# A change to a kernel

A Trainium2 kernel in Tile for eight cores. Each change is traced through the code before it is run; then its result is given, and at the end why.

## The inputs

From the reference program:

~~~python
kernel_name = 'mk_early_fusion_d1_tok_img768_r4_190a8d'
~~~

The reference program's inputs, by name, type and shape, before any split over the cores:

~~~text
x: bfloat16 [32, 3, 96, 96]
txt: bfloat16 [32, 128, 192]
L0_tok_W: bfloat16 [192, 768]
L0_tok_b: bfloat16 [192]
L0_tok_cls_tok: bfloat16 [1, 1, 192]
L0_tok_pos_emb: bfloat16 [1, 37, 192]
L0_attn_W_qkv: bfloat16 [192, 4608]
L0_attn_b_qkv: bfloat16 [4608]
L0_attn_W_proj: bfloat16 [1536, 192]
L0_attn_b_proj: bfloat16 [192]
L0_ffn_gate_w: bfloat16 [8, 192]
L0_ffn_w13: bfloat16 [8, 1024, 192]
L0_ffn_w2: bfloat16 [8, 192, 512]
L0_ffn_norm_w: bfloat16 [8, 192]
~~~

## The kernel

This version passes the check below.

~~~python
import contextlib
import ml_dtypes
import numpy as np
import concourse.bass as bass
import concourse.tile as tile
from concourse import mybir
F32 = mybir.dt.float32
F16 = mybir.dt.float16
BF16 = mybir.dt.bfloat16
AF = mybir.ActivationFunctionType
ALU = mybir.AluOpType
AX = mybir.AxisListType
PSUM = bass.MemoryType.PSUM
DRAM = bass.MemoryType.DRAM
D = 192
T = 165
NI = 37
NX = 128
CAP = 1650.0
ROWS = 8 * T
RSC = float(1.0 / np.sqrt(np.float32(192.0)))
HOLD = 4
def input_shard_spec():
    c8 = ("core_a", "core_b", "hbm")
    return {
        "x": (c8, None, None, None),
        "txt": (c8, None, None),
        "L0_ffn_w13": (c8, None, None),
        "L0_ffn_w2": (c8, None, None),
        "L0_ffn_norm_w": (c8, None),
    }
def kernel(tc, ins, outs):
    nc = tc.nc
    out = outs[0]
    groups = [list(range(8))]
    k = np.arange(128)[:, None]
    m = np.arange(128)[None, :]
    one = np.ones((128, 128))
    selm = np.zeros((128, 4 * NI))
    for c in range(4 * NI):
        selm[c % NI, c] = 1.0
        selm[NI if c % NI == 0 else NI + 1, c] = 1.0
    pmv = np.tile(np.concatenate([np.ones(8), np.zeros(8)])[None, :], (128, 1))
    cst_np = np.concatenate([k == m, k < m, one, (k < NI) * one, (k < 2 * NI) * one, (m >= NI) * one, (m >= 2 * NI) * one,
                             selm, pmv], axis=1).astype(np.float16)
    NCST = cst_np.shape[1]
    cst_d = nc.inline_tensor(cst_np, name="cst16")
    idb_d = nc.inline_tensor(np.eye(128).astype(ml_dtypes.bfloat16), name="cstid")
    with contextlib.ExitStack() as st:
        sm = st.enter_context(tc.tile_pool(name="small", bufs=4))
        cp = st.enter_context(tc.tile_pool(name="const", bufs=1))
        dr = st.enter_context(tc.tile_pool(name="dram", bufs=1, space=DRAM))
        pbig = st.enter_context(tc.tile_pool(name="pbig", bufs=3, space=PSUM))
        pe_ = st.enter_context(tc.tile_pool(name="pe", bufs=2, space=PSUM))
        stw = st.enter_context(contextlib.ExitStack())
        w1 = stw.enter_context(tc.tile_pool(name="work1", bufs=1))
        wk = stw.enter_context(tc.tile_pool(name="work", bufs=2))
        stp = stw.enter_context(contextlib.ExitStack())
        pro = stp.enter_context(tc.tile_pool(name="pro", bufs=1, side="right"))
        def big():
            return pbig.tile([128, 1024], F32, name="big")
        warm = cp.tile([128, 512], BF16, name="warm")
        nc.vector.memset(warm[:], 0.0)
        idb = cp.tile([128, 128], BF16, name="idb")
        nc.sync.dma_start(out=idb[:], in_=idb_d[:, :])
        xs = pro.tile([96, 12, 96], BF16, name="w13d")
        nc.scalar.dma_start(out=xs[:], in_=ins["x"].rearrange("b c y w -> y (b c) w"))
        tokw = pro.tile([128, 1536], BF16, name="w13s")[0:96, :].rearrange("p (i f) -> p i f", i=2)
        nc.sync.dma_start(out=tokw, in_=ins["L0_tok_W"].rearrange("(i e) f -> e i f", e=96))
        txt = pro.tile([NX, 4, D], BF16, name="txt")
        nc.scalar.dma_start(out=txt[:], in_=ins["txt"].rearrange("b t d -> t b d"))
        W = ins["L0_attn_W_qkv"]
        bq = ins["L0_attn_b_qkv"][:].unsqueeze(0)
        wA = [w1.tile([128, 1536], BF16, name=f"wA{c}") for c in range(3)]
        wB = [w1.tile([128, 1536], BF16, name=f"wB{c}") for c in range(3)]
        def wload(c):
            s_ = slice(c * 1536, (c + 1) * 1536)
            nc.sync.dma_start(out=wB[c][0:64, :], in_=W[128:192, s_])
            nc.sync.dma_start(out=wA[c][:], in_=W[0:128, s_])
            nc.gpsimd.dma_start(out=wB[c][127:128, :], in_=bq[:, s_])
        tab = pro.tile([NI + 2, D], BF16, name="tab")
        nc.sync.dma_start(out=tab[0:NI, :], in_=ins["L0_tok_pos_emb"][0])
        nc.scalar.dma_start(out=tab[NI:NI + 1, :], in_=ins["L0_tok_cls_tok"][0])
        nc.scalar.dma_start(out=tab[NI + 1:NI + 2, :], in_=ins["L0_tok_b"][:].unsqueeze(0))
        cst = cp.tile([128, NCST], F16, name="cst")
        nc.sync.dma_start(out=cst[:], in_=cst_d[:, :])
        wload(2)
        wload(0)
        wload(1)
        bproj = w1.tile([128, D], BF16, name="bproj")
        nc.sync.dma_start(out=bproj[:], in_=ins["L0_attn_b_proj"][:].unsqueeze(0).to_broadcast([128, D]))
        w2s = pro.tile([96, 2, 512], BF16, name="w2s")
        nc.sync.dma_start(out=w2s[:], in_=ins["L0_ffn_w2"][0].rearrange("(a p) h -> p a h", p=96))
        nwa = pro.tile([128, 2], BF16, name="nwa")
        nw = ins["L0_ffn_norm_w"][0].unsqueeze(1)
        nc.gpsimd.dma_start(out=nwa[:, 0:1], in_=nw[0:128, :])
        nc.gpsimd.dma_start(out=nwa[0:64, 1:2], in_=nw[128:192, :])
        nc.gpsimd.dma_start(out=nwa[64:128, 1:2], in_=nw[128:192, :])
        gate8 = pro.tile([8, D], BF16, name="gate8")
        nc.gpsimd.dma_start(out=gate8[:], in_=ins["L0_ffn_gate_w"][:, :])
        mhalf = cp.tile([128, 4], F32, name="mhalf")
        nc.vector.memset(mhalf[:], -0.5)
        ebase = cp.tile([128, 4], F32, name="ebase")
        nc.vector.memset(ebase[:], float(np.e))
        pT = w1.tile([96, 2368], BF16, name="pT")[0:48, :].rearrange("p (a b) -> p a b", a=16)
        nc.vector.memset(pT[:, :, 0:4 * NI:NI], 0.0)
        mv1 = cp.tile([128, 6, 2], F32, name="mv1")
        nc.vector.memset(mv1[:], 1.0)
        mv2 = cp.tile([128, 6, 2], F32, name="mv2")
        nc.vector.memset(mv2[:], 1.0)
        a16s = []
        for i in range(2):
            t_ = w1.tile([83, 4, 166], F16, name=f"a16_{i}")
            nc.vector.memset(t_[:, :, 165:166], 0.0)
            a16s.append(t_)
        zT = [cp.tile([128, 3, n_], F16, name=f"zT{n_}") for n_ in (512, 256)]
        nc.gpsimd.memset(zT[0][:, :, 495:512], 0.0)
        nc.gpsimd.memset(zT[1][:, :, 165:256], 0.0)
        idn = cst[:, 0:128]
        selb = pro.tile([NI + 2, 4 * NI], BF16, name="selb")
        nc.vector.tensor_copy(selb[:], cst[0:NI + 2, 896:896 + 4 * NI])
        def cm_(i, rows, cols):
            return cst[0:rows, i * 128:i * 128 + cols]
        ntok = [NX] * 4 + [3 * NI, NI]
        st.enter_context(tc.manual_schedule(engines={mybir.EngineType.PE, mybir.EngineType.Activation, mybir.EngineType.DVE}))
        wps = big()
        for _ in range(11):
            nc.tensor.matmul(wps[:, 0:512], warm[:, 0:128], warm[:], start=True, stop=True)
        tr = pro.tile([96, 2, 16, 3, 16], BF16, name="ew1")
        wt = w1.tile([96, 16, D], BF16, name="wp")[0:48]
        xr = pro.tile([96, 4, 6, 48], BF16, name="ew0")
        for b in range(4):
            nc.vector.tensor_copy(xr[:, b].rearrange("y g (c p) -> y g c p", c=3), xs[:, 3 * b:3 * b + 3, :].rearrange("y c (g p) -> y g c p", g=6))
        for i in range(2):
            nc.vector.tensor_copy(tr[:, i], tokw[:, i, :].rearrange("e (c py px) -> e py c px", c=3, py=16))
        def xflip(b, eng):
            pp = pe_.tile([48, 6, 96], BF16, name="pE")
            for gx in range(6):
                nc.tensor.transpose(pp[:, gx, :], xr[:, b, gx, :], idb[0:96, 0:96])
            o0 = b * NI + 1
            eng(pT[:, :, o0:o0 + 36].rearrange("p py (gy gx) -> p py gy gx", gx=6),
                pp[:].rearrange("p gx (gy py) -> p py gy gx", py=16))
        xflip(0, nc.scalar.copy)
        xflip(1, nc.vector.tensor_copy)
        xflip(2, nc.scalar.copy)
        for i in range(2):
            pp = pbig.tile([48, 16, 128], BF16, name="big")
            for py in range(16):
                nc.tensor.transpose(pp[:, py, 0:96], tr[:, i, py].rearrange("e c px -> e (c px)"), idb[0:96, 0:96])
            nc.vector.tensor_copy(wt[:, 0:8, i * 96:(i + 1) * 96], pp[:, 0:8, 0:96])
            nc.scalar.copy(wt[:, 8:16, i * 96:(i + 1) * 96], pp[:, 8:16, 0:96])
        hsrc = [txt[:, b, :] for b in range(4)] + [None, None]
        def tokens(i):
            nt = ntok[4 + i]
            c0 = 3 * NI * i
            po = big()
            for c in range(16):
                nc.tensor.matmul(po[0:nt, 0:D], pT[:, c, c0:c0 + nt], wt[:, c, :], start=(c == 0), stop=False)
            nc.tensor.matmul(po[0:nt, 0:D], selb[:, c0:c0 + nt], tab[:], start=False, stop=True)
            h_ = pro.tile([128, D], F32, name=f"himg{i}")
            nc.scalar.copy(h_[0:nt, :], po[0:nt, 0:D])
            hsrc[4 + i] = h_
        def stats(h, nt, mv):
            bs = sm.tile([128, 6], F32, name="bs")
            nc.vector.bn_stats(bs[0:nt, :], h[0:nt, :])
            nc.vector.bn_aggr(mv[0:nt, :], bs[0:nt, :])
        def rsq(dst, src):
            t_ = sm.tile([128, 4], F32, name="lnt")
            n_ = dst.shape[1]
            nc.gpsimd.tensor_scalar(t_[:, 0:n_], src, 1e-5, None, op0=ALU.add)
            nc.gpsimd.tensor_tensor(dst, t_[:, 0:n_], mhalf[:, 0:n_], op=ALU.pow)
        def hilo(v32, nt, hl):
            nc.scalar.activation(hl[0:nt, 0:192], v32[0:nt, :], AF.Identity)
            nc.vector.tensor_sub(hl[0:nt, 192:256], v32[0:nt, 128:192], hl[0:nt, 128:192])
            nc.vector.tensor_sub(hl[0:nt, 256:384], v32[0:nt, 0:128], hl[0:nt, 0:128])
        def transp(hl, nt):
            pp = pbig.tile([128, 3, 128], F16, name="big")
            for c in range(3):
                nc.tensor.transpose(pp[:, c, 0:nt], hl[0:nt, c * 128:(c + 1) * 128], cm_(0, nt, nt))
            return pp
        hnT = [w1.tile([128, 3, T], F16, name=f"hnT{b}") for b in range(4)]
        hnI = w1.tile([128, 2, 4 * NI], F16, name="hnI")
        hres = [None] * 6
        hls = {}
        def ln1a(i):
            nt = ntok[i]
            h = hsrc[i]
            hn = wk.tile([128, D], F32, name="hn")
            nc.vector.tensor_scalar(hn[0:nt, :], h[0:nt, :], mv1[0:nt, i, 0:1], rs1[i][0:nt, :], op0=ALU.subtract, op1=ALU.mult)
            hl = wk.tile([128, 384], F16, name="hl")
            hilo(hn, nt, hl)
            nc.vector.memset(hl[0:nt, 255:256], 1.0)
            hls[i] = hl
        def ln1b(i):
            nt = ntok[i]
            pp = transp(hls[i], nt)
            if i < 4:
                nc.scalar.copy(hnT[i][:, :, NI:T], pp[:, :, 0:nt])
            else:
                c0 = (i - 4) * 3 * NI
                nc.scalar.copy(hnI[:, :, c0:c0 + nt], pp[:, 0:2, 0:nt])
                for bl in range(nt // NI):
                    nc.vector.tensor_copy(hnT[(i - 4) * 3 + bl][:, :, 0:NI], pp[:, :, bl * NI:(bl + 1) * NI])
        def residual(i):
            nt = ntok[i]
            hr = cp.tile([128, D], F32, name=f"hres{i}")
            nc.gpsimd.tensor_tensor(hr[0:nt, :], hsrc[i][0:nt, :], bproj[0:nt, :], op=ALU.add)
            hres[i] = hr
        rs1t = cp.tile([128, 6], F32, name="rs1t")
        rs1 = [rs1t[:, i:i + 1] for i in range(6)]
        wp = w1.tile([96, 16, D], BF16, name="wp")
        nc.sync.dma_start(out=wp[:], in_=ins["L0_attn_W_proj"].rearrange("(a p) d -> p a d", p=96))
        w13s = pro.tile([128, 8, D], BF16, name="w13s")
        nc.sync.dma_start(out=w13s[:], in_=ins["L0_ffn_w13"][0].rearrange("(a p) d -> p a d", p=128))
        wpair = [None] * 2
        def dup(c):
            nc.vector.tensor_copy(wB[c][64:127, :], wB[c][0:63, :])
            if c < 2:
                wpair[c] = []
                for i, w_ in enumerate((wA[c], wB[c])):
                    t_ = w1.tile([128, 4, 2, 64], BF16, name=f"wbp{c}{i}")
                    nc.vector.tensor_copy(t_[:].rearrange("p s g d -> p g s d"),
                                          w_[:].rearrange("p (g s d) -> p g s d", g=2, s=4)[:, :, :, 128:192])
                    wpair[c].append(t_)
        vd = [dr.tile([T, 1536], F16, name=f"vd{b}") for b in range(4)]
        vsbs = {}
        def vproj(i, hfs=(0, 1)):
            nt = ntok[i]
            if hfs[0] == 0:
                vsbs[i] = w1.tile([128, 1536], F16, name="vsb")
            vsb = vsbs[i]
            for hf in hfs:
                pv = big()
                for c in range(2):
                    for kt in range(2):
                        lw = hnI[:, kt, (i - 4) * 3 * NI:(i - 4) * 3 * NI + nt] if i >= 4 else hnT[i][:, kt, NI:T]
                        c0 = (hf * 2 + c) * 384
                        nc.tensor.matmul(pv[0:nt, c * 512:c * 512 + 384], lw, (wA, wB)[kt][2][:, c0:c0 + 384], start=(kt == 0), stop=(kt == 1))
                eng = nc.scalar.copy if hf else nc.vector.tensor_copy
                eng(vsb[0:nt, hf * 768:(hf + 1) * 768].rearrange("p (a b) -> p a b", a=2),
                    pv[0:nt, :].rearrange("p (a b) -> p a b", a=2)[:, :, 0:384])
            if hfs[-1] == 0:
                return
            if i < 4:
                nc.sync.dma_start(out=vd[i][NI:T, :], in_=vsb[0:nt, :])
            else:
                for bl in range(nt // NI):
                    nc.sync.dma_start(out=vd[(i - 4) * 3 + bl][0:NI, :], in_=vsb[bl * NI:(bl + 1) * NI, :])
        vt = [None] * 4
        def vload(b):
            rows = vd[b][:].rearrange("t (s d) -> (t s) d", d=D).rearrange("(h r) d -> r h d", r=T)
            v0 = wk.tile([83, 8, D], F16, name="v0")
            v1 = wk.tile([82, 8, D], F16, name="v1")
            nc.sync.dma_start(out=v0[:], in_=rows[0:83])
            nc.sync.dma_start(out=v1[:], in_=rows[83:165])
            vt[b] = (v0, v1)
        def v4(ap, g):
            return ap.rearrange("p (t s) -> p t s", s=8)[:, :, g * 4:g * 4 + 4]
        def qkproj(b, res):
            rhs_h = [hnT[b][:, kt, :] for kt in range(3)]
            qa = [wk.tile([128, ROWS], F16, name=f"qa{i}") for i in range(2)]
            qb = wk.tile([128, ROWS], F16, name="qb")
            ka = [wk.tile([128, ROWS], F16, name=f"ka{i}") for i in range(2)]
            kb = wk.tile([128, ROWS], F16, name="kb")
            res.extend([(qa[0], ka[0]), (qa[0], ka[1]), (qa[1], ka[0]), (qb, kb)])
            pend = []
            def flush():
                for f_ in pend:
                    f_()
                pend.clear()
            def lo_op(out_, pin, hi_):
                pend.append(lambda: nc.vector.tensor_sub(out_, pin, hi_))
            def chunk_a(which, g):
                dst = (qa, ka)[which]
                wk3 = (wA[which], wB[which], wA[which])
                ps = big()
                p4 = ps[:].rearrange("p (s t) -> p s t", s=4)
                for s4 in range(4):
                    c0 = (g * 4 + s4) * D
                    for kt in range(3):
                        nc.tensor.matmul(p4[:, s4, 0:T], wk3[kt][:, c0:c0 + 128], rhs_h[kt], start=(kt == 0), stop=(kt == 2))
                pin = p4[:, :, 0:T].rearrange("p s t -> p t s")
                nc.scalar.activation(v4(dst[0][:], g), pin, AF.Identity)
                flush()
                lo_op(v4(dst[1][:], g), pin, v4(dst[0][:], g))
            def chunk_b(which):
                ps = big()
                p4 = ps[:].rearrange("p (s t) -> p s t", s=4)
                for s4 in range(4):
                    for kt in range(3):
                        lw = wpair[which][kt % 2][:, s4].rearrange("p g d -> p (g d)")
                        nc.tensor.matmul(p4[:, s4, 0:T], lw, rhs_h[kt], start=(kt == 0), stop=(kt == 2))
                hi = (qb, kb)[which]
                flush()
                for g in range(2):
                    pin = p4[g * 64:(g + 1) * 64, :, 0:T].rearrange("p s t -> p t s")
                    (nc.vector.tensor_copy if which and g else nc.scalar.copy)(v4(hi[0:64, :], g), pin)
                    if which == 0:
                        lo_op(v4(qb[64:128, :], g), pin, v4(hi[0:64, :], g))
                if which == 1:
                    nc.gpsimd.tensor_copy(kb[64:128, :], kb[0:64, :])
            chunk_b(1)
            yield
            chunk_a(1, 0)
            yield
            chunk_a(1, 1)
            yield
            chunk_b(0)
            yield
            chunk_a(0, 0)
            yield
            chunk_a(0, 1)
            yield
            flush()
        oT = [None] * 4
        oI = w1.tile([96, 2, 3, 8 * NI], F16, name="oI")
        last_exp = [None]
        class Unit:
            def __init__(self, b, hp, pairs):
                self.b, self.hp, self.pairs = b, hp, pairs
                self.a16 = a16s[hp % 2]
                self.nm = sm.tile([83, 4], F32, name="nm")
                self.ss = sm.tile([83, 4], F32, name="ss")
            def energy(self, ih):
                h = self.hp * 2 + ih
                nm, a16 = self.nm, self.a16
                pE = pe_.tile([83, 2, T], F32, name="pE")
                for j in range(2):
                    q0 = h * T + j * 82
                    for n_, (q_, k_) in enumerate(self.pairs):
                        nc.tensor.matmul(pE[:, j, :], q_[:, q0:q0 + 83], k_[:, h * T:(h + 1) * T], start=(n_ == 0), stop=(n_ == 3))
                nc.vector.tensor_reduce(nm[:, 2 * ih:2 * ih + 2], pE[:], axis=AX.X, op=ALU.max, negate=True)
                for j in range(2):
                    u = 2 * ih + j
                    nc.scalar.activation(a16[:, u, 0:T], pE[:, j, :], AF.Exp, bias=nm[:, u:u + 1], accum_out=self.ss[:, u:u + 1])
            def diag(self):
                rr = sm.tile([83, 4], F32, name="rr")
                nc.vector.reciprocal(rr[:], self.ss[:])
                self.dg = wk.tile([83, 4, 83], F16, name="dg")
                nc.vector.tensor_tensor(self.dg[:], cm_(0, 83, 83).unsqueeze(1).to_broadcast([83, 4, 83]), rr[:].unsqueeze(2).to_broadcast([83, 4, 83]), op=ALU.mult)
            def flip(self):
                pA = big()[0:83, :].rearrange("p (k c) -> p k c", k=2)
                for kt in range(2):
                    for u in range(4):
                        c0 = (u // 2) * T + (u % 2) * 82
                        nc.tensor.matmul(pA[:, kt, c0:c0 + 83], self.a16[:, u, kt * 83:kt * 83 + 83], self.dg[:, u, :], start=True, stop=True)
                self.at = wk.tile([83, 2, 2 * T], F16, name="at")
                nc.scalar.activation(self.at[:], pA[:, :, 0:2 * T], AF.Copy, scale=RSC)
            def av(self):
                b, hp = self.b, self.hp
                pO = big()[0:96, :].rearrange("p (k c) -> p k c", k=2)
                for dh in range(2):
                    for ih in range(2):
                        for kt in range(2):
                            kk = 83 - kt
                            nc.tensor.matmul(pO[:, dh, ih * T:(ih + 1) * T], vt[b][kt][:, hp * 2 + ih, dh * 96:(dh + 1) * 96],
                                             self.at[0:kk, kt, ih * T:(ih + 1) * T], start=(kt == 0), stop=(kt == 1))
                nc.vector.tensor_copy(oT[b][:, :, hp * 2 * T:(hp * 2 + 2) * T], pO[:, :, 0:2 * T])
                if hp == 0 and b < 3:
                    nc.gpsimd.tensor_copy(oI[:, :, b, :], oT[b][:, :, 0:8 * NI])
        slot = {0: 0, 1: 1, 2: 2, 4: 3, 3: 4, 5: 5}
        def proj(i):
            nt = ntok[i]
            pP = big()
            n_ = 0
            for s in range(8):
                for dh in range(2):
                    if i < 4:
                        lw = oT[i][:, dh].rearrange("p (t s) -> p t s", s=8)[:, NI:T, s]
                    elif i == 4:
                        lw = oI[:, dh].rearrange("p b (t s) -> p (b t) s", s=8)[:, :, s]
                    else:
                        lw = oT[3][:, dh].rearrange("p (t s) -> p t s", s=8)[:, 0:NI, s]
                    nc.tensor.matmul(pP[0:nt, 0:D], lw, wp[:, s * 2 + dh, :], start=(n_ == 0), stop=(n_ == 15))
                    n_ += 1
            nc.vector.tensor_add(hres[i][0:nt, :], pP[0:nt, 0:D], hres[i][0:nt, :])
            stats(hres[i], nt, mv2[:, slot[i], :])
        ealls = [cp.tile([128, 8, n_], F16, name=f"eall{n}") for n, n_ in enumerate((1024, 1024, 768))]
        gT = cp.tile([128, 2, 8], BF16, name="gT")
        def experts():
            nwf = pro.tile([128, 2], F32, name="nwf")
            nc.vector.tensor_copy(nwf[:], nwa[:])
            ews = [pro.tile([128, n_], F16, name=f"ew{n}") for n, n_ in enumerate((1024, 1024, 768))]
            for a in range(2):
                ppa = pbig.tile([128, 4, 128], BF16, name="big")
                for c in range(4):
                    nc.tensor.transpose(ppa[:, c, :], w13s[:, a * 4 + c, 0:128], idb[:])
                nc.scalar.activation(ews[0][:, a * 512:(a + 1) * 512], ppa[:].rearrange("p a b -> p (a b)"), AF.Copy, scale=nwf[:, 0:1])
                yield
            pw2 = pbig.tile([128, 4, D], BF16, name="big")
            for j in range(4):
                for a in range(2):
                    nc.tensor.transpose(pw2[:, j, a * 96:(a + 1) * 96], w2s[:, a, j * 128:(j + 1) * 128], idb[0:96, 0:96])
            nc.vector.tensor_copy(ews[2][:], pw2[:].rearrange("p a b -> p (a b)"))
            yield
            w13d = pro.tile([128, 8, 2, 64], BF16, name="w13d")
            for r in range(2):
                nc.gpsimd.tensor_copy(w13d[:, :, r, :], w13s[:, :, 128:192])
            for a in range(2):
                ppb = pbig.tile([128, 4, 128], BF16, name="big")
                for c in range(4):
                    nc.tensor.transpose(ppb[:, c, :], w13d[:, a * 4 + c, :, :].rearrange("p a b -> p (a b)"), idb[:])
                nc.scalar.activation(ews[1][:, a * 512:(a + 1) * 512], ppb[:].rearrange("p a b -> p (a b)"), AF.Copy, scale=nwf[:, 1:2])
                yield
            yield
            for n in (0, 2, 1):
                with tc.collective(replica_groups=groups, shared_outs=[ealls[n][:]], sems=1) as cc:
                    (rs_,) = cc.sems
                    cc.remote_dma_broadcast_einops(ealls[n][:], ews[n][:], remote_sem=rs_, repeat="R p f -> S p R f")
                    cc.wait_inc(rs_, 16, acquire=[ealls[n][:]])
            g8 = pro.tile([8, 2, 128], BF16, name="g8")
            nc.vector.tensor_copy(g8[:, 0, :], gate8[:, 0:128])
            nc.vector.tensor_copy(g8[:, 1, 0:64], gate8[:, 128:192])
            nc.vector.tensor_copy(g8[:, 1, 64:128], gate8[:, 128:192])
            pg = pbig.tile([128, 2, 8], BF16, name="big")
            for a in range(2):
                nc.tensor.transpose(pg[:, a, :], g8[:, a, :], idb[0:8, 0:8])
            nc.vector.tensor_copy(gT[:], pg[:])
        lsc = cp.tile([128, 6], F32, name="lsc")
        zhl = [None] * 6
        sel = cp.tile([128, 6, 8], F16, name="sel")
        wgt = cp.tile([128, 6, 8], F32, name="wgt")
        tiles_of = [(0, 1, 2, 4), (3, 5)]
        def gating(g):
            tl = tiles_of[g]
            n_ = len(tl)
            s0 = slot[tl[0]]
            sl = slice(s0, s0 + n_)
            var = mv2[:, sl, 1]
            rstd = sm.tile([128, 4], F32, name="rstd2")[:, 0:n_]
            q = sm.tile([128, 4, 4], F32, name="q4")
            q0, q1, q2, q3 = (q[:, c, 0:n_] for c in range(4))
            G = nc.gpsimd
            G.tensor_scalar(q3, var, 1e-5, None, op0=ALU.add)
            G.tensor_tensor(rstd, q3, mhalf[:, 0:n_], op=ALU.pow)
            G.tensor_tensor(q0, rstd, rstd, op=ALU.mult)
            G.tensor_tensor(q0, q0, var, op=ALU.mult)
            G.tensor_scalar(q1, q0, 4.0, 1e-6, op0=ALU.mult, op1=ALU.add)
            G.tensor_tensor(q2, q1, mhalf[:, 0:n_], op=ALU.pow)
            yield
            yield
            yield
            zsc = sm.tile([128, 4], F32, name="zsc")
            nc.vector.scalar_tensor_tensor(zsc[:, 0:n_], q2, 2.0, rstd, op0=ALU.mult, op1=ALU.mult)
            nc.vector.scalar_tensor_tensor(lsc[:, sl], q1, 0.5, q2, op0=ALU.mult, op1=ALU.mult)
            for a in range(n_):
                i = tl[a]
                nt = ntok[i]
                z = wk.tile([128, D], F32, name="hn")
                nc.vector.tensor_scalar(z[0:nt, :], hres[i][0:nt, :], mv2[0:nt, s0 + a, 0:1], zsc[0:nt, a:a + 1], op0=ALU.subtract, op1=ALU.mult)
                zhl[i] = cp.tile([128, 384], F16, name=f"zhl{i}")
                hilo(z, nt, zhl[i])
                if a % 2:
                    yield
            if g == 1:
                yield
            for a in range(n_):
                i = tl[a]
                nt = ntok[i]
                pp = transp(zhl[i], nt)
                nc.scalar.copy(zT[g][:, :, a * 128:a * 128 + nt], pp[:, :, 0:nt])
                if a % 2:
                    yield
            if g == 1:
                yield
            pl = big()
            for a in range(n_):
                for kt in range(3):
                    nc.tensor.matmul(pl[:, a * 8:a * 8 + 8], zT[g][:, kt, a * 128:(a + 1) * 128], gT[:, kt % 2, :], start=(kt == 0), stop=(kt == 2))
            yield
            def bc(ap):
                return ap.to_broadcast([128, n_, 8])
            lg = sm.tile([128, 4, 8], F32, name="lg")[:, 0:n_, :]
            nc.vector.tensor_tensor(lg, pl[:, 0:8 * n_].rearrange("p (a e) -> p a e", e=8), bc(lsc[:, sl].unsqueeze(2)), op=ALU.mult)
            m8 = sm.tile([128, 4, 8], F32, name="m8")
            for a in range(n_):
                nc.vector.max(m8[:, a, :], lg[:, a, :])
            nc.vector.tensor_tensor(sel[:, sl, :], lg, bc(m8[:, 0:n_, 1:2]), op=ALU.is_ge)
            dd = sm.tile([128, 4], F32, name="dd")[:, 0:n_]
            nc.vector.tensor_tensor(dd, m8[:, 0:n_, 1], m8[:, 0:n_, 0], op=ALU.subtract)
            ex = sm.tile([128, 4], F32, name="ex")[:, 0:n_]
            if g == 0:
                nc.scalar.activation(ex, dd, AF.Exp)
                last_exp[0] = nc.cur_bb.bb.instructions[-1]
            else:
                nc.gpsimd.tensor_tensor(ex, ebase[:, 0:n_], dd, op=ALU.pow)
            yield
            if g == 1:
                yield
                counts()
                yield
                positions()
                yield
            is1 = sm.tile([128, 4, 8], F32, name="is1")[:, 0:n_, :]
            nc.vector.tensor_tensor(is1, lg, bc(m8[:, 0:n_, 0:1]), op=ALU.is_ge)
            w1_ = sm.tile([128, 4], F32, name="w1")[:, 0:n_]
            w2_ = sm.tile([128, 4], F32, name="w2")[:, 0:n_]
            nc.vector.tensor_scalar(w1_, ex, 1.0, None, op0=ALU.add)
            nc.vector.reciprocal(w1_, w1_)
            nc.vector.tensor_tensor(w2_, w1_, ex, op=ALU.mult)
            nc.vector.tensor_tensor(w1_, w1_, w2_, op=ALU.subtract)
            nc.vector.tensor_tensor(is1, is1, bc(w1_.unsqueeze(2)), op=ALU.mult)
            wg = wgt[:, sl, :]
            nc.vector.tensor_tensor(wg, sel[:, sl, :], bc(w2_.unsqueeze(2)), op=ALU.mult)
            nc.vector.tensor_tensor(wg, wg, is1, op=ALU.add)
            yield
        order = [0, 1, 2, 4, 3, 5]
        cnt = cp.tile([128, 8], F32, name="cnt")
        call = cp.tile([128, 8, 8], F32, name="call")
        posl = cp.tile([128, 6, 8], F32, name="posl")
        msk = cp.tile([128, 8], F32, name="msk")
        cw = cp.tile([128, 6, 8], F32, name="cw")
        pid = nc.vector.partition_id()
        nc.vector.tensor_copy(msk[:], cst[:, bass.ds(NCST - 8 - pid, 8)])
        def counts():
            pc = big()
            for n_, i in enumerate(order):
                nc.tensor.matmul(pc[:, 0:8], cm_(2, ntok[i], 128), sel[0:ntok[i], slot[i], :], start=(n_ == 0), stop=(n_ == 5))
            nc.vector.tensor_copy(cnt[:], pc[:, 0:8])
            with tc.collective(replica_groups=groups, shared_outs=[call[:]], sems=1) as cc:
                (rs_,) = cc.sems
                cc.remote_dma_broadcast_einops(call[:], cnt[:], remote_sem=rs_, repeat="R p f -> S p R f")
                cc.wait_inc(rs_, 16, acquire=[call[:]])
        def positions():
            pl_ = big()
            for i in order:
                if i < 3:
                    terms = [(2, b2) for b2 in range(i)] + [(1, i), ((3, 4, 2)[i], 4)]
                elif i == 4:
                    terms = [(5, 0), (6, 1), (1, 4)]
                elif i == 3:
                    terms = [(2, 0), (2, 1), (2, 2), (2, 4), (2, 5), (1, 3)]
                else:
                    terms = [(2, 0), (2, 1), (2, 2), (2, 4), (1, 5)]
                sl = slot[i] * 8
                for n_, (ci, src) in enumerate(terms):
                    kk = ntok[src]
                    nc.tensor.matmul(pl_[:, sl:sl + 8], cm_(ci, kk, 128), sel[0:kk, slot[src], :], start=(n_ == 0), stop=(n_ == len(terms) - 1))
            nc.vector.tensor_copy(posl[:], pl_[:, 0:48].rearrange("p (a e) -> p a e", e=8))
        def combine_weights():
            cmk = cp.tile([128, 8, 8], F32, name="cmk")
            nc.vector.tensor_mul(cmk[:], call[:], msk[:].unsqueeze(2).to_broadcast([128, 8, 8]))
            off = cp.tile([128, 8], F32, name="off")
            nc.vector.tensor_reduce(off[:], cmk[:].rearrange("p r e -> p e r"), axis=AX.X, op=ALU.add)
            nc.vector.tensor_tensor(posl[:], posl[:], off[:].unsqueeze(1).to_broadcast([128, 6, 8]), op=ALU.add)
            nc.vector.scalar_tensor_tensor(cw[:], posl[:], CAP, wgt[:], op0=ALU.is_lt, op1=ALU.mult)
            sx = cp.tile([128, 6], F32, name="sx")
            nc.vector.tensor_reduce(sx[:], cw[:], axis=AX.X, op=ALU.add)
            nc.vector.tensor_tensor(sx[:], sx[:], lsc[:], op=ALU.mult)
            for i in order:
                nt = ntok[i]
                nc.vector.scalar_tensor_tensor(hres[i][0:nt, :], zhl[i][0:nt, 0:192], sx[0:nt, slot[i]:slot[i] + 1], hres[i][0:nt, :], op0=ALU.mult, op1=ALU.add)
        def step(*gens):
            for g_ in gens:
                next(g_, None)
        dup(2)
        stats(hsrc[0], 128, mv1[:, 0, :])
        rsq(rs1t[:, 0:1], mv1[:, 0:1, 1])
        for i in range(1, 4):
            stats(hsrc[i], 128, mv1[:, i, :])
        rsq(rs1t[:, 1:4], mv1[:, 1:4, 1])
        ln1a(0)
        tokens(0)
        stats(hsrc[4], ntok[4], mv1[:, 4, :])
        rsq(rs1t[:, 4:5], mv1[:, 4:5, 1])
        ln1b(0)
        vproj(0)
        dup(0)
        ln1a(4)
        dup(1)
        ln1b(4)
        allpairs = [[], [], [], []]
        for _ in qkproj(0, allpairs[0]):
            pass
        ln1a(1)
        vproj(4)
        vload(0)
        ln1b(1)
        xflip(3, nc.scalar.copy)
        ex_ = experts()
        gate0 = gating(0)
        gate1 = gating(1)
        prev = None
        for b in range(4):
            oT[b] = wk.tile([96, 2, ROWS], F16, name="oT")
            nq = qkproj(b + 1, allpairs[b + 1]) if b < 3 else None
            for hp in range(4):
                un = Unit(b, hp, allpairs[b])
                un.energy(0)
                if b < 3:
                    if hp == 0:
                        vproj(b + 1, (0,))
                    else:
                        step(nq)
                if prev is not None:
                    prev.flip()
                if b == 3:
                    step(gate0) if hp else None
                un.energy(1)
                if b < 3:
                    if hp == 0:
                        residual(b)
                        vproj(b + 1, (1,))
                        vload(b + 1) if b < 2 else None
                    else:
                        step(nq)
                elif hp:
                    step(gate0)
                un.diag()
                if prev is not None:
                    prev.av()
                if b == 3:
                    if hp == 0:
                        residual(4)
                        residual(3)
                        residual(5)
                        proj(2)
                        proj(4)
                    step(gate0)
                elif hp == 1 and b > 0:
                    proj(b - 1)
                if b == 0:
                    if hp == 1:
                        tokens(1)
                    elif hp == 2:
                        stats(hsrc[5], NI, mv1[:, 5, :])
                        rsq(rs1t[:, 5:6], mv1[:, 5:6, 1])
                        ln1a(2)
                    elif hp == 3:
                        ln1b(2)
                if b == 1:
                    if hp == 2:
                        ln1a(3)
                        ln1a(5)
                    elif hp == 3:
                        ln1b(3)
                        ln1b(5)
                if (b == 0 and hp > 0) or b == 1:
                    step(ex_)
                if b == 2 and hp == 1:
                    vproj(5)
                    vload(3)
                prev = un
            if nq is not None:
                for _ in nq:
                    pass
        step(ex_)
        stp.close()
        fp = st.enter_context(tc.tile_pool(name="ffn", bufs=2, side="right", reuse_waits="tile"))
        f1 = st.enter_context(tc.tile_pool(name="ffn1", bufs=1, side="right", reuse_waits="tile"))
        ov = out.rearrange("(r b) t d -> b t r d", b=4)
        mines = []
        held_ops = []
        def accumulate(g, e, a0, src):
            tl = tiles_of[g]
            for a in (a0, a0 + 1):
                i = tl[a]
                nt = ntok[i]
                dst = hres[i][0:nt, :] if e < 7 else mines[g][0:nt, a, :]
                nc.vector.scalar_tensor_tensor(dst, src[0:nt, a - a0, :], cw[0:nt, slot[i], e:e + 1], hres[i][0:nt, :], op0=ALU.mult, op1=ALU.add)
        def gu_step(g, e, j, act):
            N = (495, 165)[g]
            ps = big()
            for gu in range(2):
                for kt in range(2):
                    c0 = gu * 512 + j * 128
                    nc.tensor.matmul(ps[:, gu * 512:gu * 512 + N], ealls[kt][:, e, c0:c0 + 128], zT[g][:, kt, 0:N], start=(kt == 0), stop=(kt == 1))
            sg = fp.tile([128, N], F16, name="sg")
            nc.scalar.activation(sg[:], ps[:, 0:N], AF.Silu)
            nc.vector.tensor_mul(act[:, j, :], sg[:], ps[:, 512:512 + N])
        def down(g, e, act):
            tl = tiles_of[g]
            nl = len(tl)
            for a0 in range(0, nl, 2):
                pm_ = pe_.tile([128, 2, D], F32, name="pE")
                for a in (a0, a0 + 1):
                    nt = ntok[tl[a]]
                    for j in range(4):
                        nc.tensor.matmul(pm_[0:nt, a - a0, :], act[:, j, a * 128:a * 128 + nt], ealls[2][:, e, j * D:(j + 1) * D], start=(j == 0), stop=(j == 3))
                if g == 0 and e < HOLD:
                    m16 = f1.tile([128, 2, D], F16, name=f"m16_{e}_{a0}")
                    if a0 + 2 == nl:
                        nt = ntok[tl[a0 + 1]]
                        nc.scalar.copy(m16[:, 0, :], pm_[:, 0, :])
                        nc.scalar.copy(m16[0:nt, 1, :], pm_[0:nt, 1, :])
                    else:
                        nc.scalar.copy(m16[:], pm_[:])
                    held_ops.append((g, e, a0, m16))
                else:
                    accumulate(g, e, a0, pm_)
        every = [None, None]
        def gather(g):
            nl = len(tiles_of[g])
            with tc.collective(replica_groups=groups, shared_outs=[every[g][:]], sems=1) as cc:
                (rs_,) = cc.sems
                cc.remote_dma_broadcast_einops(every[g][:].rearrange("p r a d -> p r (a d)"), mines[g][:].rearrange("p a d -> p (a d)"), remote_sem=rs_, repeat="R p f -> S p R f")
                cc.wait_inc(rs_, 16, acquire=[every[g][:]])
            for bl in range(nl - 1):
                b = 3 * g + bl
                nc.sync.dma_start(out=ov[b, NI:T], in_=every[g][:, :, bl, :])
                nc.sync.dma_start(out=ov[b, 0:NI], in_=every[g][bl * NI:(bl + 1) * NI, :, nl - 1, :])
        def ffn():
            last = None
            for g in range(2):
                for e in range(8):
                    act = fp.tile([128, 4, (495, 165)[g]], F16, name="act")
                    for j in range(4):
                        gu_step(g, e, j, act)
                        if j == 1 and last is not None:
                            down(*last)
                            if last[:2] == (0, 7):
                                gather(0)
                        if g == 0 and e == HOLD and j == 0:
                            combine_weights()
                        if g == 0 and e > HOLD and held_ops:
                            accumulate(*held_ops.pop(0))
                        yield
                    last = (g, e, act)
            down(*last)
            gather(1)
        while True:
            try:
                next(gate0)
            except StopIteration:
                break
        prev.flip()
        ffn_ = ffn()
        step(ffn_, ffn_)
        prev.av()
        step(ffn_)
        proj(5)
        proj(3)
        step(ffn_, gate1)
        for n_ in range(12):
            step(ffn_, gate1)
        for _ in gate1:
            pass
        stw.close()
        f2 = st.enter_context(tc.tile_pool(name="ffn2", bufs=1))
        for g2 in range(2):
            nl2 = len(tiles_of[g2])
            mines.append(f2.tile([128, nl2, D], BF16, name=f"mine{g2}"))
            nc.gpsimd.memset(mines[g2][:, nl2 - 1, :], 0.0)
            every[g2] = f2.tile([128, 8, nl2, D], BF16, name=f"every{g2}")
        for _ in ffn_:
            pass
~~~

## The check

Each version is built for the chip and then run in the instruction-level simulator with its race detector on. The run must end, and the outputs must be finite and agree with the reference within bounds. A version can fail by a data race, a semaphore race, a deadlock, NaN or inf, wrong values, a read of memory that it has not written, or a refusal by the build. The simulator fills memory that was never written with NaN and refuses most reads of bytes that still belong to an earlier tile. Tile gives a tile its slot at its first write; tiles of one tag take their slots in the order in which the code first writes them, while other ready work may be reordered; a deadlock over slots is found when the kernel is built. The race detector takes semaphore waits and drains, with what follows from them, as order. Queue order serves between TensorE's matmuls and transposes, except in the row-tile case below; on another engine it does not order a compute instruction's write after an earlier compute instruction's read, whatever the distance. It also counts as data races, when nothing orders them, two engines on one PSUM bank and 32-partition quadrant, reads included; two matmuls from different row tiles of one tiling mode into one bank and quadrant; and two Pool instructions in which different Q7 cores both read or both write the same 16 partitions, the cores being counted from each operand's start partition. A wait on an engine's compute instruction covers its earlier compute instructions. Most reads of SBUF or PSUM bytes last written under another tensor's name are refused, padding included.

## Change 1, to the kernel above

~~~diff
--- before.py
+++ after.py
@@ -85,8 +85,8 @@
         cst = cp.tile([128, NCST], F16, name="cst")
         nc.sync.dma_start(out=cst[:], in_=cst_d[:, :])
         wload(2)
+        wload(1)
         wload(0)
-        wload(1)
         bproj = w1.tile([128, D], BF16, name="bproj")
         nc.sync.dma_start(out=bproj[:], in_=ins["L0_attn_b_proj"][:].unsqueeze(0).to_broadcast([128, D]))
         w2s = pro.tile([96, 2, 512], BF16, name="w2s")
@@ -118,14 +118,15 @@
         nc.gpsimd.memset(zT[1][:, :, 165:256], 0.0)
         idn = cst[:, 0:128]
         selb = pro.tile([NI + 2, 4 * NI], BF16, name="selb")
-        nc.vector.tensor_copy(selb[:], cst[0:NI + 2, 896:896 + 4 * NI])
         def cm_(i, rows, cols):
             return cst[0:rows, i * 128:i * 128 + cols]
         ntok = [NX] * 4 + [3 * NI, NI]
-        st.enter_context(tc.manual_schedule(engines={mybir.EngineType.PE, mybir.EngineType.Activation, mybir.EngineType.DVE}))
-        wps = big()
-        for _ in range(11):
-            nc.tensor.matmul(wps[:, 0:512], warm[:, 0:128], warm[:], start=True, stop=True)
+        st.enter_context(tc.manual_schedule(engines={mybir.EngineType.PE, mybir.EngineType.Activation, mybir.EngineType.DVE, mybir.EngineType.Pool}))
+        def keep_warm(n):
+            wps = big()
+            for _ in range(n):
+                nc.tensor.matmul(wps[:, 0:512], warm[:, 0:128], warm[:], start=True, stop=True)
+        keep_warm(12)
         tr = pro.tile([96, 2, 16, 3, 16], BF16, name="ew1")
         wt = w1.tile([96, 16, D], BF16, name="wp")[0:48]
         xr = pro.tile([96, 4, 6, 48], BF16, name="ew0")
@@ -143,12 +144,13 @@
         xflip(0, nc.scalar.copy)
         xflip(1, nc.vector.tensor_copy)
         xflip(2, nc.scalar.copy)
-        for i in range(2):
-            pp = pbig.tile([48, 16, 128], BF16, name="big")
-            for py in range(16):
-                nc.tensor.transpose(pp[:, py, 0:96], tr[:, i, py].rearrange("e c px -> e (c px)"), idb[0:96, 0:96])
-            nc.vector.tensor_copy(wt[:, 0:8, i * 96:(i + 1) * 96], pp[:, 0:8, 0:96])
-            nc.scalar.copy(wt[:, 8:16, i * 96:(i + 1) * 96], pp[:, 8:16, 0:96])
+        def wflip():
+            for i in range(2):
+                pp = pbig.tile([48, 16, 128], BF16, name="big")
+                for py in range(16):
+                    nc.tensor.transpose(pp[:, py, 0:96], tr[:, i, py].rearrange("e c px -> e (c px)"), idb[0:96, 0:96])
+                nc.vector.tensor_copy(wt[:, 0:8, i * 96:(i + 1) * 96], pp[:, 0:8, 0:96])
+                nc.scalar.copy(wt[:, 8:16, i * 96:(i + 1) * 96], pp[:, 8:16, 0:96])
         hsrc = [txt[:, b, :] for b in range(4)] + [None, None]
         def tokens(i):
             nt = ntok[4 + i]
@@ -164,13 +166,13 @@
             bs = sm.tile([128, 6], F32, name="bs")
             nc.vector.bn_stats(bs[0:nt, :], h[0:nt, :])
             nc.vector.bn_aggr(mv[0:nt, :], bs[0:nt, :])
-        def rsq(dst, src):
+        def rsq(dst, src, mu=None, nb=None):
             t_ = sm.tile([128, 4], F32, name="lnt")
             n_ = dst.shape[1]
             nc.gpsimd.tensor_scalar(t_[:, 0:n_], src, 1e-5, None, op0=ALU.add)
             nc.gpsimd.tensor_tensor(dst, t_[:, 0:n_], mhalf[:, 0:n_], op=ALU.pow)
+            nc.vector.scalar_tensor_tensor(nb, mu, -1.0, dst, op0=ALU.mult, op1=ALU.mult)
         def hilo(v32, nt, hl):
-            nc.scalar.activation(hl[0:nt, 0:192], v32[0:nt, :], AF.Identity)
             nc.vector.tensor_sub(hl[0:nt, 192:256], v32[0:nt, 128:192], hl[0:nt, 128:192])
             nc.vector.tensor_sub(hl[0:nt, 256:384], v32[0:nt, 0:128], hl[0:nt, 0:128])
         def transp(hl, nt):
@@ -186,8 +188,9 @@
             nt = ntok[i]
             h = hsrc[i]
             hn = wk.tile([128, D], F32, name="hn")
+            hl = wk.tile([128, 384], F16, name="hl")
+            nc.scalar.activation(hl[0:nt, 0:192], h[0:nt, :], AF.Identity, bias=nb1t[0:nt, i:i + 1], scale=rs1[i][0:nt, :])
             nc.vector.tensor_scalar(hn[0:nt, :], h[0:nt, :], mv1[0:nt, i, 0:1], rs1[i][0:nt, :], op0=ALU.subtract, op1=ALU.mult)
-            hl = wk.tile([128, 384], F16, name="hl")
             hilo(hn, nt, hl)
             nc.vector.memset(hl[0:nt, 255:256], 1.0)
             hls[i] = hl
@@ -198,16 +201,19 @@
                 nc.scalar.copy(hnT[i][:, :, NI:T], pp[:, :, 0:nt])
             else:
                 c0 = (i - 4) * 3 * NI
-                nc.scalar.copy(hnI[:, :, c0:c0 + nt], pp[:, 0:2, 0:nt])
                 for bl in range(nt // NI):
                     nc.vector.tensor_copy(hnT[(i - 4) * 3 + bl][:, :, 0:NI], pp[:, :, bl * NI:(bl + 1) * NI])
+                nc.scalar.copy(hnI[:, :, c0:c0 + nt], pp[:, 0:2, 0:nt])
         def residual(i):
             nt = ntok[i]
             hr = cp.tile([128, D], F32, name=f"hres{i}")
             nc.gpsimd.tensor_tensor(hr[0:nt, :], hsrc[i][0:nt, :], bproj[0:nt, :], op=ALU.add)
             hres[i] = hr
         rs1t = cp.tile([128, 6], F32, name="rs1t")
+        nb1t = cp.tile([128, 6], F32, name="nb1t")
         rs1 = [rs1t[:, i:i + 1] for i in range(6)]
+        def rsq1(i0, i1):
+            rsq(rs1t[:, i0:i1], mv1[:, i0:i1, 1], mv1[:, i0:i1, 0], nb1t[:, i0:i1])
         wp = w1.tile([96, 16, D], BF16, name="wp")
         nc.sync.dma_start(out=wp[:], in_=ins["L0_attn_W_proj"].rearrange("(a p) d -> p a d", p=96))
         w13s = pro.tile([128, 8, D], BF16, name="w13s")
@@ -428,6 +434,7 @@
             sl = slice(s0, s0 + n_)
             var = mv2[:, sl, 1]
             rstd = sm.tile([128, 4], F32, name="rstd2")[:, 0:n_]
+            nb = sm.tile([128, 4], F32, name="nb2")
             q = sm.tile([128, 4, 4], F32, name="q4")
             q0, q1, q2, q3 = (q[:, c, 0:n_] for c in range(4))
             G = nc.gpsimd
@@ -443,15 +450,21 @@
             zsc = sm.tile([128, 4], F32, name="zsc")
             nc.vector.scalar_tensor_tensor(zsc[:, 0:n_], q2, 2.0, rstd, op0=ALU.mult, op1=ALU.mult)
             nc.vector.scalar_tensor_tensor(lsc[:, sl], q1, 0.5, q2, op0=ALU.mult, op1=ALU.mult)
-            for a in range(n_):
-                i = tl[a]
-                nt = ntok[i]
-                z = wk.tile([128, D], F32, name="hn")
-                nc.vector.tensor_scalar(z[0:nt, :], hres[i][0:nt, :], mv2[0:nt, s0 + a, 0:1], zsc[0:nt, a:a + 1], op0=ALU.subtract, op1=ALU.mult)
-                zhl[i] = cp.tile([128, 384], F16, name=f"zhl{i}")
-                hilo(z, nt, zhl[i])
-                if a % 2:
-                    yield
+            nc.vector.scalar_tensor_tensor(nb[:, 0:n_], mv2[:, sl, 0], -1.0, zsc[:, 0:n_], op0=ALU.mult, op1=ALU.mult)
+            for a0 in range(0, n_, 2):
+                zz = []
+                for a in (a0, a0 + 1):
+                    i = tl[a]
+                    nt = ntok[i]
+                    z = wk.tile([128, D], F32, name="hn")
+                    zhl[i] = cp.tile([128, 384], F16, name=f"zhl{i}")
+                    nc.scalar.activation(zhl[i][0:nt, 0:192], hres[i][0:nt, :], AF.Identity, bias=nb[0:nt, a:a + 1], scale=zsc[0:nt, a:a + 1])
+                    nc.vector.tensor_scalar(z[0:nt, :], hres[i][0:nt, :], mv2[0:nt, s0 + a, 0:1], zsc[0:nt, a:a + 1], op0=ALU.subtract, op1=ALU.mult)
+                    zz.append((z, nt, zhl[i]))
+                for a_ in zz:
+                    hilo(*a_)
+                yield
+            yield
             if g == 1:
                 yield
             for a in range(n_):
@@ -553,22 +566,26 @@
         def step(*gens):
             for g_ in gens:
                 next(g_, None)
+        stats(hsrc[0], 128, mv1[:, 0, :])
+        wflip()
+        rsq1(0, 1)
+        nc.vector.tensor_copy(selb[:], cst[0:NI + 2, 896:896 + 4 * NI])
+        ln1a(0)
+        ln1b(0)
+        tokens(0)
         dup(2)
-        stats(hsrc[0], 128, mv1[:, 0, :])
-        rsq(rs1t[:, 0:1], mv1[:, 0:1, 1])
         for i in range(1, 4):
             stats(hsrc[i], 128, mv1[:, i, :])
-        rsq(rs1t[:, 1:4], mv1[:, 1:4, 1])
-        ln1a(0)
-        tokens(0)
+        vproj(0, (0,))
         stats(hsrc[4], ntok[4], mv1[:, 4, :])
-        rsq(rs1t[:, 4:5], mv1[:, 4:5, 1])
-        ln1b(0)
-        vproj(0)
-        dup(0)
+        rsq1(4, 5)
         ln1a(4)
+        vproj(0, (1,))
+        keep_warm(4)
         dup(1)
         ln1b(4)
+        dup(0)
+        rsq1(1, 4)
         allpairs = [[], [], [], []]
         for _ in qkproj(0, allpairs[0]):
             pass
@@ -594,8 +611,6 @@
                         step(nq)
                 if prev is not None:
                     prev.flip()
-                if b == 3:
-                    step(gate0) if hp else None
                 un.energy(1)
                 if b < 3:
                     if hp == 0:
@@ -604,7 +619,7 @@
                         vload(b + 1) if b < 2 else None
                     else:
                         step(nq)
-                elif hp:
+                elif hp >= 2:
                     step(gate0)
                 un.diag()
                 if prev is not None:
@@ -624,7 +639,7 @@
                         tokens(1)
                     elif hp == 2:
                         stats(hsrc[5], NI, mv1[:, 5, :])
-                        rsq(rs1t[:, 5:6], mv1[:, 5:6, 1])
+                        rsq1(5, 6)
                         ln1a(2)
                     elif hp == 3:
                         ln1b(2)
@@ -658,6 +673,20 @@
                 nt = ntok[i]
                 dst = hres[i][0:nt, :] if e < 7 else mines[g][0:nt, a, :]
                 nc.vector.scalar_tensor_tensor(dst, src[0:nt, a - a0, :], cw[0:nt, slot[i], e:e + 1], hres[i][0:nt, :], op0=ALU.mult, op1=ALU.add)
+        acc2 = {}
+        def held_add(g, e, a0, src):
+            tl = tiles_of[g]
+            for a in (a0, a0 + 1):
+                i = tl[a]
+                nt = ntok[i]
+                sc = cw[0:nt, slot[i], e:e + 1]
+                if e == 0:
+                    acc2[i] = f1.tile([128, D], F32, name=f"acc{i}")
+                    nc.scalar.activation(acc2[i][0:nt, :], src[0:nt, a - a0, :], AF.Copy, scale=sc)
+                else:
+                    tm = fp.tile([128, D], F32, name="tm")
+                    nc.scalar.activation(tm[0:nt, :], src[0:nt, a - a0, :], AF.Copy, scale=sc)
+                    nc.gpsimd.tensor_tensor(acc2[i][0:nt, :], acc2[i][0:nt, :], tm[0:nt, :], op=ALU.add)
         def gu_step(g, e, j, act):
             N = (495, 165)[g]
             ps = big()
@@ -712,8 +741,12 @@
                                 gather(0)
                         if g == 0 and e == HOLD and j == 0:
                             combine_weights()
-                        if g == 0 and e > HOLD and held_ops:
-                            accumulate(*held_ops.pop(0))
+                        if g == 0 and e >= HOLD and held_ops and (e, j) > (HOLD, 0):
+                            held_add(*held_ops.pop(0))
+                        if g == 0 and e == 7 and j == 2:
+                            for i in tiles_of[0]:
+                                nt = ntok[i]
+                                nc.vector.tensor_add(hres[i][0:nt, :], hres[i][0:nt, :], acc2[i][0:nt, :])
                         yield
                     last = (g, e, act)
             down(*last)
@@ -731,7 +764,7 @@
         proj(5)
         proj(3)
         step(ffn_, gate1)
-        for n_ in range(12):
+        for n_ in range(14):
             step(ffn_, gate1)
         for _ in gate1:
             pass
~~~

### Trace

1. The hunks in order.
- `wload` order becomes 2, 1, 0 (buffers `wA*`, `wB*`).
- The `selb` copy moves down; Pool joins `manual_schedule`; `keep_warm` replaces the 11 warm-up matmuls (tag `big`).
- The `wt` transposes become `wflip()`.
- `rsq` gains `mu`, `nb` and a DVE op; `hilo` loses its activation.
- `ln1a` writes `hl` on ScalarE from `h`; `ln1b` swaps two copies; `nb1t` and `rsq1` are new.
- `gating` gets `nb` (tag `nb2`), pairs of `z`, and an extra `yield`.
- The prologue is reordered, with `vproj(0)` split in two halves.
- In the b loop one `step(gate0)` goes and another starts at `hp >= 2`.
- `held_add` with `acc2` and tag `tm` replaces `accumulate` for held pieces; hres takes `acc2` at e=7, j=2.
- `range(12)` becomes `range(14)`.

2. Prologue reads. `selb[:]` is written after `rsq1(0, 1)` and before `tokens(0)`, which reads it. `wt` is filled by `wflip()` before `tokens(0)`, and `tr` is written before that. `wB[2]` rows 64:127 come from `dup(2)`, before `vproj(0, (0,))`. `dup(1)` and `dup(0)` both precede `qkproj(0, ...)`, whose first chunk is `chunk_b(1)`. Each read has its writer first in the text.

3. Does the split `vproj(0)` lose a half? Call `(0,)` makes `vsbs[0]`, fills columns 0:768 and returns at `if hfs[-1] == 0`. Call `(1,)` fills 768:1536 and issues the DMA. `keep_warm(4)` takes one `big` slot that nothing reads, two banks out of three such slots; its slot frees after its matmuls. Nothing is left open.

4. LayerNorm operands. `rsq1(0, 1)` writes `nb1t[:, 0:1]` as mean * -1 * rstd, and `ln1a(0)` follows. `rsq1(4, 5)` precedes `ln1a(4)`, `rsq1(1, 4)` precedes `ln1a(1)`, and `rsq1(5, 6)` precedes `ln1a(5)`. `mv1` is memset to 1.0 on all rows, so no row of `nb1t` in use is unwritten. `activation` with per-partition bias and scale pointers is legal by the Trainium skill's ScalarE page. Result: scale*h + bias equals (h - mean)*rstd up to rounding, and the low part is `v32 - hi`, so a rounding difference of the two engines lands in the low part.

5. Slots. `hl` has two buffers: 0, 4, 1, 2 are each consumed by `ln1b` in turn, and `ln1a(3)`, `ln1a(5)` hold two before `ln1b(3)`, `ln1b(5)`. In `gating` two `z` of tag `hn` are live at once, and `wk` has `bufs=2`. Can Pool in text order wait in a circle? Its early work is DMA issue and `zT` memsets, then, among others, `rsq`, `kb` copies, residuals and collectives; each of these waits on operands traced earlier. No circle shows on the printed lines.

6. `held_add` by hand. `held_ops` collects 2 pieces for each of e = 0..3, eight in all; e=3 is added by `down` at (e, j) = (4, 1), before the pop of the same trip. Pops run at indices 17 to 24, that is (4,1) to (6,0). The first two have e == 0 and create `acc2` for tiles 0, 1 and 2, 4; later ones add. At (7, 2) hres takes the sums, before e=7 makes `mines`. The Trainium skill's GPSIMD page allows a SBUF tensor add, and all operands are in SBUF. This bookkeeping is complete.

7. The generators are now counted against each other. In `ffn`, each (g, e, j) ends in one `yield`, so trip index 4*e + j. `step(ffn_, ffn_)` runs indices 0 and 1, `step(ffn_)` runs 2, `step(ffn_, gate1)` runs 3, and the loop at n_ runs index 4 + n_. Index 16 is e = 4, j = 0, where `if g == 0 and e == HOLD and j == 0:` calls `combine_weights()`. With `range(12)` the last index was 15, so that call came after `for _ in gate1: pass`. With `range(14)` the loop reaches indices 16 and 17, so the call comes at n_ = 12.

8. How far is `gate1` by then? It is stepped only here. Call 1 is in `step(ffn_, gate1)`, and n_ = 0..11 are calls 2 to 13. `step` does `ffn_` first, so at n_ = 12 `combine_weights()` is traced with 13 calls of `gate1` done.
The yields of g = 1: three after `q2` (1, 2, 3); one for the single `a0` pair (4); the new bare `yield` (5); `if g == 1: yield` (6); the transposes at a = 1 (7); `if g == 1: yield` (8); after `pl` (9); after `ex` (10); then `yield` (11), `counts()` with `yield` (12), `positions()` with `yield` (13). The block with `is1`, `w1_` and `wg` belongs to call 14.

9. Is the block of call 14 needed by `combine_weights`? It holds `wg = wgt[:, sl, :]` and `nc.vector.tensor_tensor(wg, sel[:, sl, :], bc(w2_...), op=ALU.mult)`. For g = 1, `s0 = slot[3] = 4` and `n_ = 2`, so it writes slots 4 and 5. `combine_weights` executes `nc.vector.scalar_tensor_tensor(cw[:], posl[:], CAP, wgt[:], op0=ALU.is_lt, op1=ALU.mult)` over all six slots. `posl` and `call` are ready, from calls 12 and 13. `wgt[:, 4:6, :]` has no writer before it: `wgt` is a `bufs=1` tile without a memset, and g = 0 wrote slots 0..3 only.

10. Could the engine reorder it back? Both ops are on DVE, which is under `manual_schedule`, and dependencies follow the text: the later write of `wgt[:, 4:6]` is a write after read, so it waits. The read therefore takes 2 x 8 floats per partition that nobody wrote, on every core and schedule. The earlier text had 13 yields, spent exactly by call 13, and `combine_weights` ran later; the extra `yield` makes it 14 and the two longer trips bring `combine_weights` forward. The NaN would pass on through `cw` to `sx` and `hres[3]`, `hres[5]`, but the read comes first.

11. Weighing. The prologue, slots and held sums close. The fault of steps 7 to 10 is certain: `combine_weights` is expected to read `wgt` slots 4 and 5 before any write. The first thing met is the read of unwritten memory; NaN is its consequence. The forecast is G, with E as the neighbouring label.

Verdict before the run: it reads memory that it has not written, or goes out of bounds (chance of passing: 4 in 100).

### Result

The version deadlocked.

~~~text
concourse.bass_interp.DeadlockException: Deadlock detected!
Tile wp_193 (needed by I-276, InstTensorCopy from kernel.py::152) is waiting for a slot of tag 'wp' (without tag= or offset=, a tile's tag is its name) of pool 'work1' (bufs=1); all of that tag's slots are held by wp_232.
If the tiles on a line above must be live at the same time, raise bufs= for their tag or give some of them another tag.
Core 0, ins I-277, InstTensorCopy from kernel.py::153 deadlocked waiting for instruction I-276, InstTensorCopy from kernel.py::152 to complete in instruction I-277
Core 0, ins I-295, InstTensorCopy from kernel.py::152 deadlocked waiting for instruction I-276, InstTensorCopy from kernel.py::152 to start in instruction I-295
Core 0, ins I-296, InstTensorCopy from kernel.py::153 deadlocked waiting for instruction I-295, InstTensorCopy from kernel.py::152 to complete in instruction I-296
Core 0, ins I-296, InstTensorCopy from kernel.py::153 deadlocked waiting for instruction I-277, InstTensorCopy from kernel.py::153 to start in instruction I-296
Core 0, ins I-300, InstTensorScalarPtr from kernel.py::174 deadlocked waiting for instruction I-295, InstTensorCopy from kernel.py::152 to start in instruction I-300
Core 0, ins I-301, InstTensorCopy from kernel.py::572 deadlocked waiting for instruction I-300, InstTensorScalarPtr from kernel.py::174 to start in instruction I-301
Core 0, ins I-304, InstActivation from kernel.py::192 deadlocked waiting for instruction I-300, InstTensorScalarPtr from kernel.py::174 to complete in instruction I-304
Core 0, ins I-304, InstActivation from kernel.py::192 deadlocked waiting for instruction I-296, InstTensorCopy from kernel.py::153 to start in instruction I-304
Core 0, ins I-305, InstTensorScalarPtr from kernel.py::193 deadlocked waiting for instruction I-301, InstTensorCopy from kernel.py::572 to start in instruction I-305
Core 0, ins I-306, InstTensorTensor from kernel.py::176 deadlocked waiti
~~~

## Trying a fix

The message says that wp_193, needed by the copy at line 152 inside `wflip()`, waits for the one slot of tag `wp`, held by wp_232. wp_193 is `wt`; wp_232 is the projection weight `wp`. Moving the transposes into `wflip()`, called after the `wp` DMA, made that DMA the tag's first write. `proj` reads `wp` only after attention, which needs `tokens(0)`, which reads `wt`: a circle. The DMA must follow the first write of `wt`; `bufs=2` would only spend space. The reused tags `w13s`, `w13d`, `ew0` and `ew1` keep their order. Steps 7 to 10 also hold: at n_ = 12 `combine_weights` precedes call 14 of `gate1`, the writer of `wgt` slots 4 and 5. Stepping `gate1` first in that loop cures it and keeps the 14 trips.

~~~diff
--- before.py
+++ after.py
@@ -215,6 +215,4 @@
         def rsq1(i0, i1):
             rsq(rs1t[:, i0:i1], mv1[:, i0:i1, 1], mv1[:, i0:i1, 0], nb1t[:, i0:i1])
-        wp = w1.tile([96, 16, D], BF16, name="wp")
-        nc.sync.dma_start(out=wp[:], in_=ins["L0_attn_W_proj"].rearrange("(a p) d -> p a d", p=96))
         w13s = pro.tile([128, 8, D], BF16, name="w13s")
         nc.sync.dma_start(out=w13s[:], in_=ins["L0_ffn_w13"][0].rearrange("(a p) d -> p a d", p=128))
@@ -569,4 +567,6 @@
         stats(hsrc[0], 128, mv1[:, 0, :])
         wflip()
+        wp = w1.tile([96, 16, D], BF16, name="wp")
+        nc.sync.dma_start(out=wp[:], in_=ins["L0_attn_W_proj"].rearrange("(a p) d -> p a d", p=96))
         rsq1(0, 1)
         nc.vector.tensor_copy(selb[:], cst[0:NI + 2, 896:896 + 4 * NI])
@@ -766,5 +766,5 @@
         step(ffn_, gate1)
         for n_ in range(14):
-            step(ffn_, gate1)
+            step(gate1, ffn_)
         for _ in gate1:
             pass
~~~

`wt` now takes the slot first, and the `wp` DMA waits for its last reader in `tokens(1)`, as in the passing kernel. At n_ = 12 call 14 of `gate1` writes `wgt` before trip index 16 calls `combine_weights`. The swap adds no tile and no slot. Left as risks are a fault that the deadlock hid, such as Pool in text order; this does not show in a count of the printed tiles. Chance of passing: 82 in 100.

The patched version passed the check.

The run confirms that the moved `wp` DMA ends the deadlock, and the patched version, which was not run on a chip, meets no further fault. The patch cures the fault and keeps the 14 trips; the DMA had to wait for `tokens(1)` anyway. In the loop `gate1` is now traced ahead of each `ffn_` trip. No run tested that hunk alone. The DMA could also stand just after `tokens(0)`. The try says too much with "must" and "would only spend space": a second slot for tag `wp`, if there is room, would also break this circle, as the message suggests.

## Why change 1 failed

The case is decided by the rule, stated with the check, that tiles of one tag are first written in code order; with `bufs=1` the first of them holds the slot until its last reader is done. In the first kernel the copies into `wt` stood in the text before the `wp` DMA, and that order alone protected them. The later readers did no harm there: `wp` simply waited for `tokens(1)`, which comes before any `proj`.

On a chip. The build stops while the instructions are being ordered, so no program exists and nothing reaches a chip.

The trace in hindsight. Step 2 is true but stops short: "`wt` is filled by `wflip()` before `tokens(0)`" checks the writer against the reader, but not whose slot the writer gets. Step 5 counted the slots of `hl` and `hn` and looked for a circle through Pool, without visiting tag `wp`. Both `name="wp"` lines, `bufs=1` and the unmoved `nc.sync.dma_start(out=wp[:], ...)` were printed. Placing the call of `wflip()` against that DMA would have shown the reversal.

Step 11's "The prologue, slots and held sums close" is false for the slot of tag `wp`. Its "The first thing met is the read of unwritten memory" also falls, since the build stops sooner.

Steps 7 to 10 hold: in the failing version `combine_weights()` comes one call of `gate1` too early. No run showed that fault, because the deadlock hid it. The patched version does not have it: at n_ = 12 call 14 of `gate1` is traced before trip index 16.

To carry over. When a change moves a tile's first write, here into a function called later, list every other tile of the same tag and compare the order of their first writes. With `bufs=1`, a later tile that moves ahead while its readers depend on work that reads the earlier one closes a cycle.
